# A change to a kernel

A Trainium2 kernel in raw Bass for eight cores. Each change is traced through the code before it is run; then its result is given, and at the end why.

## The inputs

The reference program's inputs, by name, type and shape, before any split over the cores:

~~~text
x: float32 [1, 16, 2048, 2048]
L0_conv_w: float32 [1, 16, 16]
L0_conv_qw1: float32 [1, 2048, 1, 2, 16]
L0_conv_qw2: float32 [1, 2048, 1, 2, 16]
L0_conv_kw1: float32 [1, 2048, 1, 2, 16]
L0_conv_kw2: float32 [1, 2048, 1, 2, 16]
L0_conv_qdd: float32 [1, 2048, 1, 16]
L0_conv_kdd: float32 [1, 2048, 1, 16]
L1_conv_qw1: float32 [1, 2048, 1, 2, 16]
L1_conv_qw2: float32 [1, 2048, 1, 2, 16]
L1_conv_kw1: float32 [1, 2048, 1, 2, 16]
L1_conv_kw2: float32 [1, 2048, 1, 2, 16]
L1_conv_qdd: float32 [1, 2048, 1, 16]
L1_conv_kdd: float32 [1, 2048, 1, 16]
L1_conv_w: float32 [1, 16, 16]
~~~

## The kernel

This version passes the check below.

~~~python
from contextlib import ExitStack
import concourse.bass as bass
from concourse import mybir
ALU = mybir.AluOpType
ACT = mybir.ActivationFunctionType
AX = mybir.AxisListType
F32 = mybir.dt.float32
P = 128
LAYERS = 2
RANK = 2
CORES = 8
TB = 128
SB = 2
MATS = TB
BATCHES = TB // MATS
PIECES = 1
SIDE = 128
PAIRS = SIDE // SB
GROUP = 8
GROUPS = SIDE // GROUP
GROUP_PAIRS = GROUP // SB
SLOTS = 4
ROUND = GROUP * SLOTS
ROUNDS = SIDE // ROUND
RINGS = 2
STAGES = 8
AHEAD = STAGES - RINGS
FIRSTS = RANK + 1
DEPTH = 3
WARMUPS = 9
PARTS = 2
PHASES = (("k", 0), ("q", 0), ("q", 1), ("k", 1))
def build(nc, x, base, q_factors, k_factors, out):
    STRIPS, HALVES = x.shape[:2]
    M = base.shape[2]
    FACTORS = FIRSTS + RANK * M
    E = P // M
    BLOCKS = STRIPS // PAIRS
    TILES = [(h, bl) for h in range(HALVES) for bl in range(BLOCKS)]
    STEPS = [(tile, p, r) for tile in range(len(TILES)) for p in range(len(PHASES)) for r in range(ROUNDS)]
    assert x.shape[2] == 1 and TB == SIDE
    def table_of(step):
        tile, p, r = STEPS[step]
        kind, layer = PHASES[p]
        return kind, layer, TILES[tile][kind == "k"], r
    first_step = {}
    for step in range(len(STEPS)):
        first_step.setdefault(table_of(step), step)
    fresh = [step for step in range(len(STEPS)) if first_step[table_of(step)] == step]
    again = [step for step in range(len(STEPS)) if step not in fresh]
    whole, early, late = range(ROUND), range(ROUND // 2), range(ROUND // 2, ROUND)
    dve_steps = (1, 3)
    items = {"dve": [(0, early)] + [(step, whole) for step in dve_steps]}
    items["pool"] = [(0, late)] + [(step, whole) for step in fresh if step and step not in dve_steps]
    with ExitStack() as ctx:
        def sb(name, shape):
            return ctx.enter_context(nc.sbuf_tensor(name, shape, F32))
        def sem(name):
            return ctx.enter_context(nc.semaphore(name))
        tiles_sb = [sb(f"tile{h}", [P, PAIRS, SIDE, SB]) for h in range(2)]
        ring = sb("ring", [P, RINGS, ROUND, M, E])
        table = sb("table", [P, STAGES, ROUND, M])
        ident = sb("ident", [P, P])
        same_e = sb("same_e", [P, E])
        same_m = sb("same_m", [P, M])
        base_sb = sb("base_sb", [P, LAYERS, M])
        warm = sb("warm", [P, 1])
        factors = {b: sb(f"{b}_factors", [P, DEPTH, ROUND, FACTORS]) for b in items}
        diags = {b: sb(f"{b}_diag", [P, ROUND, M]) for b in items}
        tables = nc.dram_tensor("tables", [len(fresh), P, ROUND, M], F32).ap()
        prod = ctx.enter_context(nc.psum_tensor("prod", [P, SLOTS, GROUP, P], F32))
        base_loaded = sem("base_loaded")
        x_loaded = [sem(f"x_loaded{c}") for c in range(GROUPS)]
        stored = [sem(f"stored{c}") for c in range(GROUPS)]
        factors_loaded = {b: [sem(f"{b}_factors_loaded{i}") for i in range(DEPTH)] for b in items}
        ident_zero = sem("ident_zero")
        ident_ready = sem("ident_ready")
        masks_ready = sem("masks_ready")
        base_ready = sem("base_ready")
        warmed = sem("warmed")
        multiplied_out = {b: sem(f"{b}_multiplied_out") for b in items}
        summed = {b: sem(f"{b}_summed") for b in items}
        built = {b: sem(f"{b}_built") for b in items}
        saved = [sem(f"saved{i}") for i in range(STAGES)]
        reloaded = [sem(f"reloaded{i}") for i in range(STAGES)]
        filled = {b: [sem(f"{b}_filled{i}") for i in range(RINGS)] for b in ("dve", "act")}
        first_filled = {b: sem(f"{b}_first_filled") for b in filled}
        multiplied = sem("multiplied")
        act_evac = sem("act_evac")
        dve_evac = sem("dve_evac")
        part_multiplied = sem("part_multiplied")
        part_added = sem("part_added")
        def group(tile, p, b):
            return (tile * len(PHASES) + p) * GROUPS + b
        def evacuated(tile, p, b):
            return (act_evac, dve_evac)[p % 2], (tile * 2 + p // 2) * GROUPS + b + 1
        own_es = {"dve": range(E // 2), "act": range(E // 2, E)}
        def wait_filled(eng, step):
            for b in ("dve", "act"):
                eng.wait_ge(filled[b][step % RINGS], step // RINGS + 1)
        def built_by(step, those):
            b = "dve" if (step, those) in items["dve"] else "pool"
            return built[b], items[b].index((step, those)) + 1
        def slot_count(some, step):
            return sum(s % STAGES == step % STAGES and s <= step for s in some)
        def saved_by(step):
            return saved[step % STAGES], slot_count(fresh, step) * 16
        def make(eng, b, i):
            step, those = items[b][i]
            kind, layer = table_of(step)[:2]
            count = len(those)
            sums = sum(2 if table_of(o)[0] == "q" else 1 for o, _ in items[b][:i])
            entries, diag = table[:, step % STAGES, those.start:those.stop, :], diags[b][:, :count, :]
            factor = factors[b][:, i % DEPTH, :count, :]
            first = factor[:, :, :RANK].rearrange("p r (f o) -> p r f o", o=1).broadcast_to([P, count, RANK, M])
            of_diag = factor[:, :, RANK:FIRSTS].broadcast_to([P, count, M])
            second = factor[:, :, FIRSTS:].rearrange("p r (f n) -> p r f n", f=RANK)
            eng.wait_ge(factors_loaded[b][i % DEPTH], (i // DEPTH + 1) * 16)
            if i:
                eng.wait_ge(built[b], i)
            eng.tensor_tensor(diag, same_m[:, :].rearrange("p (o n) -> p o n", o=1).broadcast_to([P, count, M]),
                              of_diag, ALU.mult).then_inc(multiplied_out[b], 1)
            eng.tensor_tensor(second, second, first, ALU.mult).then_inc(multiplied_out[b], 1)
            if kind == "q":
                eng.wait_ge(base_ready, 1)
                eng.wait_ge(multiplied_out[b], i * 2 + 1)
                eng.tensor_tensor(diag, diag, base_sb[:, layer, :].rearrange("p (o n) -> p o n", o=1).broadcast_to(
                    [P, count, M]), ALU.add).then_inc(summed[b], 1)
                sums += 1
            if step >= STAGES:
                wait_filled(eng, step - STAGES)
                if step - STAGES in fresh:
                    eng.wait_ge(*saved_by(step - STAGES))
            eng.wait_ge(multiplied_out[b], i * 2 + 2)
            eng.tensor_tensor(entries, second[:, :, 0, :], second[:, :, 1, :], ALU.add).then_inc(summed[b], 1)
            eng.wait_ge(summed[b], sums + 1)
            eng.tensor_tensor(entries, entries, diag, ALU.add).then_inc(built[b], 1)
        def ready_to_spread(eng, step, those):
            if step >= RINGS:
                tile, p, r = STEPS[step - RINGS]
                eng.wait_ge(multiplied, group(tile, p, r * SLOTS + SLOTS - 1) + 1)
            if step in fresh:
                eng.wait_ge(*built_by(step, those))
            else:
                eng.wait_ge(reloaded[step % STAGES], slot_count(again, step) * 16)
        def to_spread(step, those, e):
            return (ring[:, step % RINGS, those.start:those.stop, :, e],
                    table[:, step % STAGES, those.start:those.stop, :])
        def tile_of(tile, p, b):
            kind, layer = PHASES[p]
            buf = tiles_sb[(tile + 1 - layer) % 2]
            if kind == "k":
                return buf[:, b * GROUP_PAIRS:(b + 1) * GROUP_PAIRS, :, :]
            return buf[:, :, b * GROUP:(b + 1) * GROUP, :]
        def products(p, b):
            v = prod[:, b % SLOTS, :, :]
            if PHASES[p][0] == "k":
                return v.rearrange("p (a w) t -> p a t w", w=SB)
            return v.rearrange("p t (a w) -> p a t w", w=SB)
        part_pairs = GROUP_PAIRS // PARTS
        def in_parts(tile, p, b):
            return group(tile, p, b) >= group(len(TILES), 0, 0) - SLOTS
        def parts_of(b):
            first = (b - (GROUPS - SLOTS)) * PARTS + 1
            return [(first + i, slice(i * part_pairs, (i + 1) * part_pairs)) for i in range(PARTS)]
        block = ctx.enter_context(nc.Block())
        @block.sync
        def _(sp):
            def strips(of, tile, those):
                h, bl = TILES[tile]
                first = bl * PAIRS
                return of[first + those.start:first + those.stop, h, 0, :, :, :].rearrange("a p t w -> p a t w")
            def load_x(tile, c):
                those = slice(c * GROUP_PAIRS, (c + 1) * GROUP_PAIRS)
                sp.dma_start(tiles_sb[tile % 2][:, those, :, :], strips(x, tile, those)).then_inc(x_loaded[c], 16)
            def store(tile, c):
                first = c * GROUP_PAIRS
                if not in_parts(tile, 3, c):
                    sp.wait_ge(*evacuated(tile, 3, c))
                    sp.dma_start(strips(out, tile, slice(first, first + GROUP_PAIRS)), tile_of(tile, 3, c)
                                 ).then_inc(stored[c], 16)
                    return
                for n, part in parts_of(c):
                    sp.wait_ge(part_added, n)
                    sp.dma_start(strips(out, tile, slice(first + part.start, first + part.stop)),
                                 tile_of(tile, 3, c)[:, part, :, :]).then_inc(stored[c], 16)
            def load_factors(b, i):
                step, those = items[b][i]
                kind, layer, which, r = table_of(step)
                if i >= DEPTH:
                    sp.wait_ge(built[b], i - DEPTH + 1)
                dst = factors[b][:, i % DEPTH, :len(those), :].rearrange("p r f -> p (r f)")
                first = r * ROUND + those.start
                if kind == "q":
                    src = q_factors[layer, which, 0][:, first * FACTORS:(first + len(those)) * FACTORS]
                else:
                    first = (which * SIDE + first) // SB
                    src = k_factors[layer, first:first + len(those) // SB, 0, :, :].rearrange("a p f -> p a f")
                    dst = dst.rearrange("p (a f) -> p a f", f=SB * FACTORS)
                sp.dma_start(dst, src).then_inc(factors_loaded[b][i % DEPTH], 16)
            def save(step):
                for those in (early, late) if step == 0 else (whole,):
                    sp.wait_ge(*built_by(step, those))
                sp.dma_start(tables[fresh.index(step)], table[:, step % STAGES, :, :]
                             ).then_inc(saved[step % STAGES], 16)
            def reload(step):
                wait_filled(sp, step - STAGES)
                if step - STAGES in fresh:
                    sp.wait_ge(*saved_by(step - STAGES))
                origin = first_step[table_of(step)]
                sp.wait_ge(*saved_by(origin))
                sp.dma_start(table[:, step % STAGES, :, :], tables[fresh.index(origin)]
                             ).then_inc(reloaded[step % STAGES], 16)
            load_factors("dve", 0)
            load_factors("pool", 0)
            load_x(0, 0)
            load_factors("dve", 1)
            load_x(0, 1)
            load_factors("pool", 1)
            load_x(0, 2)
            sp.dma_start(base_sb[:, :, :], base.rearrange("l p n -> p l n")).then_inc(base_loaded, 16)
            load_x(0, 3)
            load_factors("dve", 2)
            load_x(0, 4)
            load_factors("pool", 2)
            for c in range(5, 9):
                load_x(0, c)
            load_factors("pool", 3)
            for c in range(9, GROUPS):
                load_x(0, c)
            for step, (tile, p, r) in enumerate(STEPS):
                if step in fresh:
                    save(step)
                later = step + AHEAD
                if later in again:
                    reload(later)
                elif (later, whole) in items["pool"] and items["pool"].index((later, whole)) > DEPTH:
                    load_factors("pool", items["pool"].index((later, whole)))
                if p == 3:
                    for c in range(r * SLOTS, (r + 1) * SLOTS):
                        if tile + 1 < len(TILES):
                            sp.wait_ge(multiplied, group(tile, p, c) + 1)
                            load_x(tile + 1, c)
                        store(tile, c)
            for c in range(GROUPS):
                sp.wait_ge(stored[c], (len(TILES) + (PARTS - 1) * in_parts(len(TILES) - 1, 3, c)) * 16)
        @block.gpsimd
        def _(pool):
            pool.memset(ident[:, :], 0.0).then_inc(ident_zero, 1)
            pool.wait_ge(ident_zero, 1)
            pool.affine_select(out=ident[:, :], in_=ident[:, :], compare_op=ALU.not_equal, fill=1.0,
                               base=0, pattern=[[-1, P]], channel_multiplier=1).then_inc(ident_ready, 1)
            pool.wait_ge(masks_ready, 2)
            for i in range(len(items["pool"])):
                make(pool, "pool", i)
        @block.vector
        def _(dve):
            def spread(step, those, es):
                ready_to_spread(dve, step, those)
                for e in es:
                    dst, src = to_spread(step, those, e)
                    last = dve.tensor_scalar(dst, src, same_e[:, e:e + 1], None, ALU.mult)
                last.then_inc(first_filled["dve"] if those == early else filled["dve"][step % RINGS], 1)
            def evacuate(tile, p, b):
                there = tile_of(tile, p, b)
                if in_parts(tile, p, b):
                    for n, part in parts_of(b):
                        dve.wait_ge(part_multiplied, n)
                        dve.tensor_tensor(there[:, part, :, :], products(p, b)[:, part, :, :], there[:, part, :, :],
                                          ALU.add).then_inc(part_added, 1)
                    return
                dve.wait_ge(multiplied, group(tile, p, b) + 1)
                dve.tensor_tensor(there, products(p, b), there, ALU.add).then_inc(dve_evac, 1)
            dve.wait_ge(ident_ready, 1)
            dve.tensor_reduce(same_m[:, :], ident[:, :].rearrange("p (m e) -> p m e", e=E), AX.X, ALU.add
                              ).then_inc(masks_ready, 1)
            dve.tensor_reduce(same_e[:, :], ident[:, :].rearrange("p (m e) -> p e m", e=E), AX.X, ALU.add
                              ).then_inc(masks_ready, 1)
            dve.wait_ge(masks_ready, 2)
            make(dve, "dve", 0)
            spread(0, early, own_es["dve"])
            spread(0, late, own_es["dve"])
            for step, (tile, p, r) in enumerate(STEPS):
                if step + 1 in dve_steps:
                    make(dve, "dve", dve_steps.index(step + 1) + 1)
                if step + 1 < len(STEPS):
                    spread(step + 1, whole, own_es["dve"])
                if step == 0:
                    dve.wait_ge(base_loaded, 16)
                    dve.tensor_tensor(base_sb[:, :, :], base_sb[:, :, :],
                                      same_m[:, :].rearrange("p (o n) -> p o n", o=1).broadcast_to([P, LAYERS, M]),
                                      ALU.add).then_inc(base_ready, 1)
                if p % 2:
                    if r == 0:
                        dve.wait_ge(*evacuated(tile, p - 1, GROUPS - 1))
                    for s in range(SLOTS):
                        evacuate(tile, p, r * SLOTS + s)
        @block.scalar
        def _(act):
            def spread(step, those, es):
                ready_to_spread(act, step, those)
                for e in es:
                    dst, src = to_spread(step, those, e)
                    last = act.activation(dst, src, ACT.Copy, scale=same_e[:, e:e + 1])
                last.then_inc(first_filled["act"] if those == early else filled["act"][step % RINGS], 1)
            def evacuate(tile, p, b):
                if p == 0 and tile:
                    act.wait_ge(stored[b], tile * 16)
                act.wait_ge(multiplied, group(tile, p, b) + 1)
                act.activation(tile_of(tile, p, b), products(p, b), ACT.Copy).then_inc(act_evac, 1)
            act.wait_ge(masks_ready, 2)
            act.activation(warm[:, :], same_e[:, :1], ACT.Copy).then_inc(warmed, 1)
            act.wait_ge(warmed, 1)
            spread(0, early, own_es["act"])
            spread(0, late, own_es["act"])
            for step, (tile, p, r) in enumerate(STEPS):
                if step + 1 < len(STEPS):
                    spread(step + 1, whole, own_es["act"])
                if p % 2 == 0:
                    for s in range(SLOTS):
                        evacuate(tile, p, r * SLOTS + s)
        @block.tensor
        def _(pe):
            pe.wait_ge(ident_ready, 1)
            for j in range(WARMUPS):
                pe.matmul(prod[:, SLOTS - 1, j % GROUP, :], ident[:, :], ident[:, :], start=True, stop=True)
            for step, (tile, p, r) in enumerate(STEPS):
                kind, layer = PHASES[p]
                src = tiles_sb[(tile + layer) % 2]
                for s in range(SLOTS):
                    b = r * SLOTS + s
                    g = group(tile, p, b)
                    if step == 0 and s == 0:
                        pe.wait_ge(first_filled["dve"], 1)
                        pe.wait_ge(first_filled["act"], 1)
                    elif s == 0 or (step == 0 and s * GROUP == late.start):
                        wait_filled(pe, step)
                    if g >= SLOTS:
                        pe.wait_ge(*evacuated(*divmod((g - SLOTS) // GROUPS, len(PHASES)), (g - SLOTS) % GROUPS))
                    if p == 0:
                        pe.wait_ge(x_loaded[b], tile * 16 + 16)
                    if p == 2:
                        pe.wait_ge(*evacuated(tile, 1, b))
                    for j in range(GROUP):
                        at = b * GROUP + j
                        cols = src[:, at // SB, :, at % SB] if kind == "k" else src[:, :, at, :]
                        last = pe.matmul(prod[:, s, j, :], ring[:, step % RINGS, s * GROUP + j, :, :].rearrange(
                            "p n e -> p (n e)"), cols, start=True, stop=True)
                        if in_parts(tile, p, b) and (j + 1) % (part_pairs * SB) == 0:
                            last.then_inc(part_multiplied, 1)
                    if not in_parts(tile, p, b):
                        last.then_inc(multiplied, 1)
def kernel(**inputs):
    import numpy as np
    import concourse.bacc as bacc
    from concourse.bass_utils import run_bass_kernel_spmd
    _, M, T, S = inputs["x"].shape
    E = P // M
    HALVES = T // E // TB
    STRIPS = S // CORES // SB
    arrays = [{} for _ in range(CORES)]
    nc = bacc.Bacc("TRN2", target_bir_lowering=False, num_devices=1)
    def dram(name, every):
        for core, a in enumerate(every):
            arrays[core][name] = a
        return nc.dram_tensor(name, every[0].shape, F32, kind="ExternalInput").ap()
    def layers(part):
        return np.stack([np.asarray(inputs[f"L{l}_conv_{part}"]) for l in range(LAYERS)]).squeeze()
    def own(a):
        return [np.ascontiguousarray(c) for c in a]
    xs = np.asarray(inputs["x"]).reshape(M, E, HALVES, BATCHES, MATS, CORES, STRIPS, SB)
    x = dram("x_tiles", own(xs.transpose(5, 6, 2, 3, 0, 1, 4, 7).reshape(CORES, STRIPS, HALVES, BATCHES, P, MATS, SB)))
    base = dram("base", [np.repeat(layers("w"), E, axis=1)] * CORES)
    def factors(kind):
        first = np.concatenate([layers(kind + "w1"), layers(kind + "dd")[:, :, None]], axis=2)
        second = layers(kind + "w2")
        first = first.transpose(3, 0, 1, 2)
        second = np.broadcast_to(second.reshape(1, *second.shape[:2], RANK * M), (*first.shape[:3], RANK * M))
        return np.concatenate([first, second], axis=3)
    q = factors("q").reshape(M, LAYERS, E, HALVES, PIECES, -1).transpose(1, 3, 4, 0, 2, 5)
    q_factors = dram("q_factors", [np.ascontiguousarray(q).reshape(LAYERS, HALVES, PIECES, P, -1)] * CORES)
    k = factors("k").reshape(M, LAYERS, CORES, STRIPS, PIECES, -1).transpose(2, 1, 3, 4, 0, 5)
    k_factors = dram("k_factors", own(np.repeat(k, E, axis=4)))
    out = nc.dram_tensor("out_tiles", x.shape, F32, kind="ExternalOutput").ap()
    build(nc, x, base, q_factors, k_factors, out)
    r = run_bass_kernel_spmd(nc, arrays, core_ids=list(range(CORES)))
    ys = np.stack([r.results[c]["out_tiles"] for c in range(CORES)])
    ys = ys.reshape(CORES, STRIPS, HALVES, BATCHES, M, E, MATS, SB).transpose(4, 5, 2, 3, 6, 0, 1, 7)
    return np.ascontiguousarray(ys).reshape(1, M, T, S)
~~~

## The check

Each version is built for the chip and then run in the instruction-level simulator with its race detector on. The run must end, and the outputs must be finite and agree with the reference within bounds. A version can fail by a data race, a semaphore race, a deadlock, NaN or inf, wrong values, a read of memory that it has not written, or a refusal by the build. The simulator fills memory that was never written with NaN and refuses most reads of bytes that still belong to an earlier tile.

## Change 1, to the kernel above

~~~diff
--- before.py
+++ after.py
@@ -19,14 +19,15 @@
 GROUP = 8
 GROUPS = SIDE // GROUP
 GROUP_PAIRS = GROUP // SB
-SLOTS = 4
-ROUND = GROUP * SLOTS
-ROUNDS = SIDE // ROUND
+STEP = 32
+STEP_GROUPS = STEP // GROUP
+STEP_PAIRS = STEP // SB
+ROUNDS = SIDE // STEP
+SLOTS = 3
 RINGS = 2
-STAGES = 8
-AHEAD = STAGES - RINGS
+K_SLOTS = 4
 FIRSTS = RANK + 1
-DEPTH = 3
+DEPTHS = {"dve": 2, "pool": 3}
 WARMUPS = 9
 PARTS = 2
 PHASES = (("k", 0), ("q", 0), ("q", 1), ("k", 1))
@@ -36,43 +37,54 @@
     FACTORS = FIRSTS + RANK * M
     E = P // M
     BLOCKS = STRIPS // PAIRS
+    PIECE = SIDE // E
+    PIECE_PAIRS = PIECE // SB
     TILES = [(h, bl) for h in range(HALVES) for bl in range(BLOCKS)]
     STEPS = [(tile, p, r) for tile in range(len(TILES)) for p in range(len(PHASES)) for r in range(ROUNDS)]
-    assert x.shape[2] == 1 and TB == SIDE
-    def table_of(step):
-        tile, p, r = STEPS[step]
-        kind, layer = PHASES[p]
-        return kind, layer, TILES[tile][kind == "k"], r
-    first_step = {}
-    for step in range(len(STEPS)):
-        first_step.setdefault(table_of(step), step)
-    fresh = [step for step in range(len(STEPS)) if first_step[table_of(step)] == step]
-    again = [step for step in range(len(STEPS)) if step not in fresh]
-    whole, early, late = range(ROUND), range(ROUND // 2), range(ROUND // 2, ROUND)
-    dve_steps = (1, 3)
-    items = {"dve": [(0, early)] + [(step, whole) for step in dve_steps]}
-    items["pool"] = [(0, late)] + [(step, whole) for step in fresh if step and step not in dve_steps]
+    K_STEPS = [step for step, (_, p, _) in enumerate(STEPS) if PHASES[p][0] == "k"]
+    assert x.shape[2] == 1 and TB == SIDE and STEP % PIECE == 0
+    early, late = range(STEP // 2), range(STEP // 2, STEP)
+    items = {
+        "dve": [("first", early)] + [("piece", (layer, bl)) for layer, bl in ((0, 0), (1, 0), (0, 1), (1, 1))],
+        "pool": [("first", late)] + [("rows", (h, layer, r)) for h in range(HALVES) for layer in range(LAYERS)
+                                     for r in range(ROUNDS)],
+    }
+    def chunks_of(step):
+        if step == 0:
+            return [("dve", range(0, 1)), ("act", range(1, 2)), ("dve", range(2, 3)), ("act", range(3, 4))]
+        tile, p, _ = STEPS[step - 1]
+        if p % 2 == 0:
+            return [("dve", range(0, 2)), ("dve", range(2, 4))]
+        if tile < BLOCKS:
+            return [("act", range(0, 3)), ("dve", range(3, 4))]
+        return [("act", range(0, 2)), ("pool", range(2, 3)), ("dve", range(3, 4))]
     with ExitStack() as ctx:
         def sb(name, shape):
             return ctx.enter_context(nc.sbuf_tensor(name, shape, F32))
         def sem(name):
             return ctx.enter_context(nc.semaphore(name))
         tiles_sb = [sb(f"tile{h}", [P, PAIRS, SIDE, SB]) for h in range(2)]
-        ring = sb("ring", [P, RINGS, ROUND, M, E])
-        table = sb("table", [P, STAGES, ROUND, M])
+        ring = sb("ring", [P, RINGS, STEP, M, E])
+        q_table = sb("q_table", [P, LAYERS, ROUNDS, STEP, M])
+        k_table = sb("k_table", [P, K_SLOTS, STEP, M])
+        pieces = sb("pieces", [P, 2, PIECE, M])
         ident = sb("ident", [P, P])
         same_e = sb("same_e", [P, E])
         same_m = sb("same_m", [P, M])
+        same_m_of_piece = sb("same_m_of_piece", [P, M])
         base_sb = sb("base_sb", [P, LAYERS, M])
         warm = sb("warm", [P, 1])
-        factors = {b: sb(f"{b}_factors", [P, DEPTH, ROUND, FACTORS]) for b in items}
-        diags = {b: sb(f"{b}_diag", [P, ROUND, M]) for b in items}
-        tables = nc.dram_tensor("tables", [len(fresh), P, ROUND, M], F32).ap()
+        largest = {"dve": PIECE, "pool": STEP}
+        factors = {b: sb(f"{b}_factors", [P, DEPTHS[b], largest[b], FACTORS]) for b in items}
+        diags = {b: sb(f"{b}_diag", [P, largest[b], M]) for b in items}
+        columns = nc.dram_tensor("columns", [LAYERS, BLOCKS, E, M, PIECE * M], F32).ap()
         prod = ctx.enter_context(nc.psum_tensor("prod", [P, SLOTS, GROUP, P], F32))
+        mask = ctx.enter_context(nc.psum_tensor("mask", [P, E], F32))
+        idle = ctx.enter_context(nc.psum_tensor("idle", [P, P], F32))
         base_loaded = sem("base_loaded")
         x_loaded = [sem(f"x_loaded{c}") for c in range(GROUPS)]
         stored = [sem(f"stored{c}") for c in range(GROUPS)]
-        factors_loaded = {b: [sem(f"{b}_factors_loaded{i}") for i in range(DEPTH)] for b in items}
+        factors_loaded = {b: [sem(f"{b}_factors_loaded{i}") for i in range(DEPTHS[b])] for b in items}
         ident_zero = sem("ident_zero")
         ident_ready = sem("ident_ready")
         masks_ready = sem("masks_ready")
@@ -81,10 +93,9 @@
         multiplied_out = {b: sem(f"{b}_multiplied_out") for b in items}
         summed = {b: sem(f"{b}_summed") for b in items}
         built = {b: sem(f"{b}_built") for b in items}
-        saved = [sem(f"saved{i}") for i in range(STAGES)]
-        reloaded = [sem(f"reloaded{i}") for i in range(STAGES)]
-        filled = {b: [sem(f"{b}_filled{i}") for i in range(RINGS)] for b in ("dve", "act")}
-        first_filled = {b: sem(f"{b}_first_filled") for b in filled}
+        saved = [sem(f"saved{i}") for i in range(LAYERS * BLOCKS)]
+        k_loaded = [sem(f"k_loaded{i}") for i in range(K_SLOTS)]
+        filled = {b: [sem(f"{b}_filled{i}") for i in range(RINGS)] for b in ("dve", "act", "pool")}
         multiplied = sem("multiplied")
         act_evac = sem("act_evac")
         dve_evac = sem("dve_evac")
@@ -94,66 +105,93 @@
             return (tile * len(PHASES) + p) * GROUPS + b
         def evacuated(tile, p, b):
             return (act_evac, dve_evac)[p % 2], (tile * 2 + p // 2) * GROUPS + b + 1
-        own_es = {"dve": range(E // 2), "act": range(E // 2, E)}
-        def wait_filled(eng, step):
-            for b in ("dve", "act"):
-                eng.wait_ge(filled[b][step % RINGS], step // RINGS + 1)
-        def built_by(step, those):
-            b = "dve" if (step, those) in items["dve"] else "pool"
-            return built[b], items[b].index((step, those)) + 1
-        def slot_count(some, step):
-            return sum(s % STAGES == step % STAGES and s <= step for s in some)
-        def saved_by(step):
-            return saved[step % STAGES], slot_count(fresh, step) * 16
+        def filled_by(step, slot):
+            b = next(b for b, slots in chunks_of(step) if slot in slots)
+            before = sum(o == b for s in range(step % RINGS, step, RINGS) for o, _ in chunks_of(s))
+            those = [slots for o, slots in chunks_of(step) if o == b]
+            return filled[b][step % RINGS], before + next(i for i, slots in enumerate(those) if slot in slots) + 1
+        def wait_spread(eng, step):
+            for _, slots in chunks_of(step):
+                eng.wait_ge(*filled_by(step, slots[0]))
+        def built_by(b, kind, what):
+            return built[b], items[b].index((kind, what)) + 1
+        def k_slot(step):
+            return K_STEPS.index(step) % K_SLOTS
+        def k_loads(step):
+            return K_STEPS.index(step) // K_SLOTS + (k_slot(step) > 0)
+        def table_of(step):
+            tile, p, r = STEPS[step]
+            kind, layer = PHASES[p]
+            return k_table[:, k_slot(step), :, :] if kind == "k" else q_table[:, layer, r, :, :]
+        def factor_dmas(b, i):
+            return E if items[b][i][0] == "piece" else 1
+        def factors_there(b, i):
+            depth = DEPTHS[b]
+            return factors_loaded[b][i % depth], sum(factor_dmas(b, o) for o in range(i % depth, i + 1, depth)) * 16
         def make(eng, b, i):
-            step, those = items[b][i]
-            kind, layer = table_of(step)[:2]
-            count = len(those)
-            sums = sum(2 if table_of(o)[0] == "q" else 1 for o, _ in items[b][:i])
-            entries, diag = table[:, step % STAGES, those.start:those.stop, :], diags[b][:, :count, :]
-            factor = factors[b][:, i % DEPTH, :count, :]
+            kind, what = items[b][i]
+            count = {"first": STEP // 2, "piece": PIECE, "rows": STEP}[kind]
+            sums = sum(2 if o == "rows" else 1 for o, _ in items[b][:i])
+            diag, factor = diags[b][:, :count, :], factors[b][:, i % DEPTHS[b], :count, :]
             first = factor[:, :, :RANK].rearrange("p r (f o) -> p r f o", o=1).broadcast_to([P, count, RANK, M])
             of_diag = factor[:, :, RANK:FIRSTS].broadcast_to([P, count, M])
             second = factor[:, :, FIRSTS:].rearrange("p r (f n) -> p r f n", f=RANK)
-            eng.wait_ge(factors_loaded[b][i % DEPTH], (i // DEPTH + 1) * 16)
+            same = same_m_of_piece if kind == "piece" else same_m
+            if kind == "first":
+                entries = k_table[:, 0, what.start:what.stop, :]
+            elif kind == "piece":
+                entries = pieces[:, i % 2, :, :]
+            else:
+                h, layer, r = what
+                entries = q_table[:, layer, r, :, :]
+            eng.wait_ge(*factors_there(b, i))
             if i:
                 eng.wait_ge(built[b], i)
-            eng.tensor_tensor(diag, same_m[:, :].rearrange("p (o n) -> p o n", o=1).broadcast_to([P, count, M]),
+            eng.tensor_tensor(diag, same[:, :].rearrange("p (o n) -> p o n", o=1).broadcast_to([P, count, M]),
                               of_diag, ALU.mult).then_inc(multiplied_out[b], 1)
             eng.tensor_tensor(second, second, first, ALU.mult).then_inc(multiplied_out[b], 1)
-            if kind == "q":
+            if kind == "piece" and i > 2:
+                eng.wait_ge(saved[i - 3], 16)
+            if kind == "rows":
                 eng.wait_ge(base_ready, 1)
                 eng.wait_ge(multiplied_out[b], i * 2 + 1)
                 eng.tensor_tensor(diag, diag, base_sb[:, layer, :].rearrange("p (o n) -> p o n", o=1).broadcast_to(
                     [P, count, M]), ALU.add).then_inc(summed[b], 1)
                 sums += 1
-            if step >= STAGES:
-                wait_filled(eng, step - STAGES)
-                if step - STAGES in fresh:
-                    eng.wait_ge(*saved_by(step - STAGES))
+                if h:
+                    wait_spread(eng, STEPS.index((h * BLOCKS - 1, PHASES.index(("q", layer)), r)))
             eng.wait_ge(multiplied_out[b], i * 2 + 2)
             eng.tensor_tensor(entries, second[:, :, 0, :], second[:, :, 1, :], ALU.add).then_inc(summed[b], 1)
             eng.wait_ge(summed[b], sums + 1)
             eng.tensor_tensor(entries, entries, diag, ALU.add).then_inc(built[b], 1)
-        def ready_to_spread(eng, step, those):
+        def ready_to_spread(eng, step, slots):
+            tile, p, r = STEPS[step]
             if step >= RINGS:
-                tile, p, r = STEPS[step - RINGS]
-                eng.wait_ge(multiplied, group(tile, p, r * SLOTS + SLOTS - 1) + 1)
-            if step in fresh:
-                eng.wait_ge(*built_by(step, those))
+                before = STEPS[step - RINGS]
+                eng.wait_ge(multiplied, group(*before[:2], before[2] * STEP_GROUPS + slots[-1]) + 1)
+            if step == 0:
+                eng.wait_ge(built["dve" if slots[-1] * GROUP < late.start else "pool"], 1)
+            elif PHASES[p][0] == "k":
+                eng.wait_ge(k_loaded[k_slot(step)], k_loads(step) * 32)
             else:
-                eng.wait_ge(reloaded[step % STAGES], slot_count(again, step) * 16)
-        def to_spread(step, those, e):
-            return (ring[:, step % RINGS, those.start:those.stop, :, e],
-                    table[:, step % STAGES, those.start:those.stop, :])
+                eng.wait_ge(*built_by("pool", "rows", (TILES[tile][0], PHASES[p][1], r)))
+        def matrices(slots):
+            return slice(slots.start * GROUP, slots.stop * GROUP)
+        def spread_e(step, slots, e):
+            return ring[:, step % RINGS, matrices(slots), :, e], table_of(step)[:, matrices(slots), :]
+        def spread_all(step, slots, of_e):
+            shape = [P, len(slots) * GROUP, M, E]
+            return (ring[:, step % RINGS, matrices(slots), :, :],
+                    table_of(step)[:, matrices(slots), :].rearrange("p j (n o) -> p j n o", o=1).broadcast_to(shape),
+                    of_e[:, :].rearrange("p (a b e) -> p a b e", a=1, b=1).broadcast_to(shape), ALU.mult)
         def tile_of(tile, p, b):
             kind, layer = PHASES[p]
             buf = tiles_sb[(tile + 1 - layer) % 2]
             if kind == "k":
                 return buf[:, b * GROUP_PAIRS:(b + 1) * GROUP_PAIRS, :, :]
             return buf[:, :, b * GROUP:(b + 1) * GROUP, :]
-        def products(p, b):
-            v = prod[:, b % SLOTS, :, :]
+        def products(tile, p, b):
+            v = prod[:, group(tile, p, b) % SLOTS, :, :]
             if PHASES[p][0] == "k":
                 return v.rearrange("p (a w) t -> p a t w", w=SB)
             return v.rearrange("p t (a w) -> p a t w", w=SB)
@@ -164,6 +202,27 @@
             first = (b - (GROUPS - SLOTS)) * PARTS + 1
             return [(first + i, slice(i * part_pairs, (i + 1) * part_pairs)) for i in range(PARTS)]
         block = ctx.enter_context(nc.Block())
+        def load_factors(eng, b, i):
+            kind, what = items[b][i]
+            if i >= DEPTHS[b]:
+                eng.wait_ge(built[b], i - DEPTHS[b] + 1)
+            there, loaded = factors[b][:, i % DEPTHS[b], :, :], factors_loaded[b][i % DEPTHS[b]]
+            if kind == "rows":
+                h, layer, r = what
+                eng.dma_start(there.rearrange("p r f -> p (r f)"),
+                              q_factors[layer, h, 0][:, r * STEP * FACTORS:(r + 1) * STEP * FACTORS]
+                              ).then_inc(loaded, 16)
+            elif kind == "first":
+                eng.dma_start(there[:, :len(what), :].rearrange("p (a w) f -> p a (w f)", w=SB),
+                              k_factors[0, what.start // SB:what.stop // SB, 0, :, :].rearrange("a p f -> p a f")
+                              ).then_inc(loaded, 16)
+            else:
+                layer, bl = what
+                for share in range(E):
+                    first = bl * PAIRS + share * PIECE_PAIRS
+                    some = k_factors[layer, first:first + PIECE_PAIRS, 0, :, :].rearrange("a (m e) f -> e m a f", e=E)
+                    eng.dma_start(there[share * M:(share + 1) * M, :, :].rearrange("p (a w) f -> p a (w f)", w=SB),
+                                  some[0]).then_inc(loaded, 16)
         @block.sync
         def _(sp):
             def strips(of, tile, those):
@@ -184,60 +243,62 @@
                     sp.wait_ge(part_added, n)
                     sp.dma_start(strips(out, tile, slice(first + part.start, first + part.stop)),
                                  tile_of(tile, 3, c)[:, part, :, :]).then_inc(stored[c], 16)
-            def load_factors(b, i):
-                step, those = items[b][i]
-                kind, layer, which, r = table_of(step)
-                if i >= DEPTH:
-                    sp.wait_ge(built[b], i - DEPTH + 1)
-                dst = factors[b][:, i % DEPTH, :len(those), :].rearrange("p r f -> p (r f)")
-                first = r * ROUND + those.start
-                if kind == "q":
-                    src = q_factors[layer, which, 0][:, first * FACTORS:(first + len(those)) * FACTORS]
-                else:
-                    first = (which * SIDE + first) // SB
-                    src = k_factors[layer, first:first + len(those) // SB, 0, :, :].rearrange("a p f -> p a f")
-                    dst = dst.rearrange("p (a f) -> p a f", f=SB * FACTORS)
-                sp.dma_start(dst, src).then_inc(factors_loaded[b][i % DEPTH], 16)
-            def save(step):
-                for those in (early, late) if step == 0 else (whole,):
-                    sp.wait_ge(*built_by(step, those))
-                sp.dma_start(tables[fresh.index(step)], table[:, step % STAGES, :, :]
-                             ).then_inc(saved[step % STAGES], 16)
-            def reload(step):
-                wait_filled(sp, step - STAGES)
-                if step - STAGES in fresh:
-                    sp.wait_ge(*saved_by(step - STAGES))
-                origin = first_step[table_of(step)]
-                sp.wait_ge(*saved_by(origin))
-                sp.dma_start(table[:, step % STAGES, :, :], tables[fresh.index(origin)]
-                             ).then_inc(reloaded[step % STAGES], 16)
-            load_factors("dve", 0)
-            load_factors("pool", 0)
+            def save(n):
+                layer, bl = items["dve"][n + 1][1]
+                sp.wait_ge(built["dve"], n + 2)
+                sp.dma_start(columns[layer, bl].rearrange("e m f -> (e m) f"),
+                             pieces[:, (n + 1) % 2, :, :].rearrange("p r n -> p (r n)")).then_inc(saved[n], 16)
+            def load_columns(i):
+                step = K_STEPS[i]
+                tile, p, r = STEPS[step]
+                what = PHASES[p][1], TILES[tile][1]
+                if i >= K_SLOTS:
+                    wait_spread(sp, K_STEPS[i - K_SLOTS])
+                sp.wait_ge(saved[items["dve"].index(("piece", what)) - 1], 16)
+                for half in range(STEP // PIECE):
+                    some = columns[what[0], what[1], r * (STEP // PIECE) + half]
+                    sp.dma_start(k_table[:, i % K_SLOTS, half * PIECE:(half + 1) * PIECE, :].rearrange("p r n -> p (r n)"),
+                                 some.rearrange("m (o f) -> m o f", o=1).broadcast_to([M, E, PIECE * M])
+                                 ).then_inc(k_loaded[i % K_SLOTS], 16)
+            load_factors(sp, "dve", 0)
+            load_factors(sp, "pool", 0)
             load_x(0, 0)
-            load_factors("dve", 1)
             load_x(0, 1)
-            load_factors("pool", 1)
-            load_x(0, 2)
+            load_factors(sp, "pool", 1)
             sp.dma_start(base_sb[:, :, :], base.rearrange("l p n -> p l n")).then_inc(base_loaded, 16)
-            load_x(0, 3)
-            load_factors("dve", 2)
-            load_x(0, 4)
-            load_factors("pool", 2)
-            for c in range(5, 9):
+            for c in range(2, 5):
                 load_x(0, c)
-            load_factors("pool", 3)
-            for c in range(9, GROUPS):
+            save(0)
+            for i in range(1, K_SLOTS):
+                load_columns(i)
+            load_x(0, 5)
+            load_x(0, 6)
+            load_factors(sp, "pool", 2)
+            for c in range(7, 12):
                 load_x(0, c)
+            load_factors(sp, "pool", 3)
+            for c in range(12, GROUPS):
+                load_x(0, c)
+            for n in range(1, LAYERS * BLOCKS):
+                load_factors(sp, "dve", n + 1)
+                if n == 1:
+                    load_factors(sp, "pool", 4)
+                    load_factors(sp, "pool", 5)
+                save(n)
+                if n == 1:
+                    for i in range(K_SLOTS, 2 * K_SLOTS):
+                        load_columns(i)
+                    for i in range(6, ROUNDS * LAYERS + 1):
+                        load_factors(sp, "pool", i)
             for step, (tile, p, r) in enumerate(STEPS):
-                if step in fresh:
-                    save(step)
-                later = step + AHEAD
-                if later in again:
-                    reload(later)
-                elif (later, whole) in items["pool"] and items["pool"].index((later, whole)) > DEPTH:
-                    load_factors("pool", items["pool"].index((later, whole)))
+                if step in K_STEPS:
+                    i = K_STEPS.index(step) + K_SLOTS
+                    if 2 * K_SLOTS <= i < len(K_STEPS):
+                        load_columns(i)
+                if p in (1, 2) and tile % BLOCKS == BLOCKS - 1 and tile + 1 < len(TILES):
+                    load_factors(sp, "pool", 1 + TILES[tile + 1][0] * LAYERS * ROUNDS + (p - 1) * ROUNDS + r)
                 if p == 3:
-                    for c in range(r * SLOTS, (r + 1) * SLOTS):
+                    for c in range(r * STEP_GROUPS, (r + 1) * STEP_GROUPS):
                         if tile + 1 < len(TILES):
                             sp.wait_ge(multiplied, group(tile, p, c) + 1)
                             load_x(tile + 1, c)
@@ -250,91 +311,100 @@
             pool.wait_ge(ident_zero, 1)
             pool.affine_select(out=ident[:, :], in_=ident[:, :], compare_op=ALU.not_equal, fill=1.0,
                                base=0, pattern=[[-1, P]], channel_multiplier=1).then_inc(ident_ready, 1)
-            pool.wait_ge(masks_ready, 2)
+            pool.wait_ge(masks_ready, 4)
             for i in range(len(items["pool"])):
                 make(pool, "pool", i)
+            for step in range(1, len(STEPS)):
+                for b, slots in chunks_of(step):
+                    if b == "pool":
+                        ready_to_spread(pool, step, slots)
+                        pool.tensor_tensor(*spread_all(step, slots, same_e)).then_inc(filled["pool"][step % RINGS], 1)
         @block.vector
         def _(dve):
-            def spread(step, those, es):
-                ready_to_spread(dve, step, those)
-                for e in es:
-                    dst, src = to_spread(step, those, e)
-                    last = dve.tensor_scalar(dst, src, same_e[:, e:e + 1], None, ALU.mult)
-                last.then_inc(first_filled["dve"] if those == early else filled["dve"][step % RINGS], 1)
+            def spread(step, at=None):
+                for i, (b, slots) in enumerate(chunks_of(step)):
+                    if b == "dve" and at in (None, i):
+                        ready_to_spread(dve, step, slots)
+                        dve.tensor_tensor(*spread_all(step, slots, mask)).then_inc(filled["dve"][step % RINGS], 1)
             def evacuate(tile, p, b):
                 there = tile_of(tile, p, b)
                 if in_parts(tile, p, b):
                     for n, part in parts_of(b):
                         dve.wait_ge(part_multiplied, n)
-                        dve.tensor_tensor(there[:, part, :, :], products(p, b)[:, part, :, :], there[:, part, :, :],
-                                          ALU.add).then_inc(part_added, 1)
+                        dve.tensor_tensor(there[:, part, :, :], products(tile, p, b)[:, part, :, :],
+                                          there[:, part, :, :], ALU.add).then_inc(part_added, 1)
                     return
                 dve.wait_ge(multiplied, group(tile, p, b) + 1)
-                dve.tensor_tensor(there, products(p, b), there, ALU.add).then_inc(dve_evac, 1)
+                dve.tensor_tensor(there, products(tile, p, b), there, ALU.add).then_inc(dve_evac, 1)
             dve.wait_ge(ident_ready, 1)
             dve.tensor_reduce(same_m[:, :], ident[:, :].rearrange("p (m e) -> p m e", e=E), AX.X, ALU.add
                               ).then_inc(masks_ready, 1)
             dve.tensor_reduce(same_e[:, :], ident[:, :].rearrange("p (m e) -> p e m", e=E), AX.X, ALU.add
                               ).then_inc(masks_ready, 1)
-            dve.wait_ge(masks_ready, 2)
+            dve.tensor_reduce(mask[:, :], ident[:, :].rearrange("p (m e) -> p e m", e=E), AX.X, ALU.add
+                              ).then_inc(masks_ready, 1)
+            dve.tensor_reduce(same_m_of_piece[:, :], ident[:, :].rearrange("p (e m) -> p m e", e=E), AX.X, ALU.add
+                              ).then_inc(masks_ready, 1)
+            dve.wait_ge(masks_ready, 4)
             make(dve, "dve", 0)
-            spread(0, early, own_es["dve"])
-            spread(0, late, own_es["dve"])
+            spread(0, at=0)
+            make(dve, "dve", 1)
+            spread(0, at=2)
+            dve.wait_ge(base_loaded, 16)
+            dve.tensor_tensor(base_sb[:, :, :], base_sb[:, :, :],
+                              same_m[:, :].rearrange("p (o n) -> p o n", o=1).broadcast_to([P, LAYERS, M]),
+                              ALU.add).then_inc(base_ready, 1)
             for step, (tile, p, r) in enumerate(STEPS):
-                if step + 1 in dve_steps:
-                    make(dve, "dve", dve_steps.index(step + 1) + 1)
-                if step + 1 < len(STEPS):
-                    spread(step + 1, whole, own_es["dve"])
-                if step == 0:
-                    dve.wait_ge(base_loaded, 16)
-                    dve.tensor_tensor(base_sb[:, :, :], base_sb[:, :, :],
-                                      same_m[:, :].rearrange("p (o n) -> p o n", o=1).broadcast_to([P, LAYERS, M]),
-                                      ALU.add).then_inc(base_ready, 1)
-                if p % 2:
-                    if r == 0:
-                        dve.wait_ge(*evacuated(tile, p - 1, GROUPS - 1))
-                    for s in range(SLOTS):
-                        evacuate(tile, p, r * SLOTS + s)
+                if p % 2 == 0:
+                    spread(step + 1)
+                    if (tile, p) == (0, 2) and r < LAYERS * BLOCKS - 1:
+                        make(dve, "dve", r + 2)
+                    continue
+                if r == 0:
+                    dve.wait_ge(*evacuated(tile, p - 1, GROUPS - 1))
+                for s in range(STEP_GROUPS):
+                    evacuate(tile, p, r * STEP_GROUPS + s)
+                    if s == 1 and step + 1 < len(STEPS):
+                        spread(step + 1)
         @block.scalar
         def _(act):
-            def spread(step, those, es):
-                ready_to_spread(act, step, those)
-                for e in es:
-                    dst, src = to_spread(step, those, e)
-                    last = act.activation(dst, src, ACT.Copy, scale=same_e[:, e:e + 1])
-                last.then_inc(first_filled["act"] if those == early else filled["act"][step % RINGS], 1)
+            def spread(step, at=None):
+                for i, (b, slots) in enumerate(chunks_of(step)):
+                    if b == "act" and at in (None, i):
+                        ready_to_spread(act, step, slots)
+                        for e in range(E):
+                            dst, src = spread_e(step, slots, e)
+                            last = act.activation(dst, src, ACT.Copy, scale=same_e[:, e:e + 1])
+                        last.then_inc(filled["act"][step % RINGS], 1)
             def evacuate(tile, p, b):
                 if p == 0 and tile:
                     act.wait_ge(stored[b], tile * 16)
                 act.wait_ge(multiplied, group(tile, p, b) + 1)
-                act.activation(tile_of(tile, p, b), products(p, b), ACT.Copy).then_inc(act_evac, 1)
-            act.wait_ge(masks_ready, 2)
+                act.activation(tile_of(tile, p, b), products(tile, p, b), ACT.Copy).then_inc(act_evac, 1)
+            load_factors(act, "dve", 1)
+            act.wait_ge(masks_ready, 4)
             act.activation(warm[:, :], same_e[:, :1], ACT.Copy).then_inc(warmed, 1)
             act.wait_ge(warmed, 1)
-            spread(0, early, own_es["act"])
-            spread(0, late, own_es["act"])
+            spread(0)
             for step, (tile, p, r) in enumerate(STEPS):
-                if step + 1 < len(STEPS):
-                    spread(step + 1, whole, own_es["act"])
                 if p % 2 == 0:
-                    for s in range(SLOTS):
-                        evacuate(tile, p, r * SLOTS + s)
+                    for s in range(STEP_GROUPS):
+                        evacuate(tile, p, r * STEP_GROUPS + s)
+                elif step + 1 < len(STEPS):
+                    spread(step + 1)
         @block.tensor
         def _(pe):
             pe.wait_ge(ident_ready, 1)
             for j in range(WARMUPS):
-                pe.matmul(prod[:, SLOTS - 1, j % GROUP, :], ident[:, :], ident[:, :], start=True, stop=True)
+                pe.matmul(idle[:, :], ident[:, :], ident[:, :], start=True, stop=True)
             for step, (tile, p, r) in enumerate(STEPS):
                 kind, layer = PHASES[p]
                 src = tiles_sb[(tile + layer) % 2]
-                for s in range(SLOTS):
-                    b = r * SLOTS + s
+                for s in range(STEP_GROUPS):
+                    b = r * STEP_GROUPS + s
                     g = group(tile, p, b)
-                    if step == 0 and s == 0:
-                        pe.wait_ge(first_filled["dve"], 1)
-                        pe.wait_ge(first_filled["act"], 1)
-                    elif s == 0 or (step == 0 and s * GROUP == late.start):
-                        wait_filled(pe, step)
+                    if s in [slots[0] for _, slots in chunks_of(step)]:
+                        pe.wait_ge(*filled_by(step, s))
                     if g >= SLOTS:
                         pe.wait_ge(*evacuated(*divmod((g - SLOTS) // GROUPS, len(PHASES)), (g - SLOTS) % GROUPS))
                     if p == 0:
@@ -344,7 +414,7 @@
                     for j in range(GROUP):
                         at = b * GROUP + j
                         cols = src[:, at // SB, :, at % SB] if kind == "k" else src[:, :, at, :]
-                        last = pe.matmul(prod[:, s, j, :], ring[:, step % RINGS, s * GROUP + j, :, :].rearrange(
+                        last = pe.matmul(prod[:, g % SLOTS, j, :], ring[:, step % RINGS, s * GROUP + j, :, :].rearrange(
                             "p n e -> p (n e)"), cols, start=True, stop=True)
                         if in_parts(tile, p, b) and (j + 1) % (part_pairs * SB) == 0:
                             last.then_inc(part_multiplied, 1)
~~~

### Trace

1. Hunks in order.
- Constants: `SLOTS` 4 to 3, `STEP = 32`, `K_SLOTS = 4`, `DEPTHS`, no `STAGES`.
- Items: dve gets "first" plus four "piece" items; pool gets "first" plus "rows"; `chunks_of` splits spreading over dve, act and pool.
- Buffers: `q_table`, `k_table`, `pieces`, `same_m_of_piece`, DRAM `columns`, PSUM `mask` and `idle`.
- Semaphores: `saved` (4), `k_loaded` (4), `filled` for three engines; `reloaded` and `first_filled` are gone.
- Helpers: `filled_by`, `wait_spread`, `k_loads`, `factors_there`, `make`, `ready_to_spread`, `spread_all`, `products(tile, p, b)`.
- SP: `save`, `load_columns`, a new prologue and loop.
- Pool, DVE, ACT: new spread order; DVE makes pieces 2 to 4 in tile 0, phase 2. PE: `g % SLOTS`, warmups into `idle`.

2. Shapes. `k_loads(step) * 32` matches two DMAs per column load, so STEP // PIECE = 2, PIECE = 16, E = 8, M = 16, FACTORS = 35. The literal piece list has blocks 0 and 1, so BLOCKS = 2. Within tile 0, step = 4p + r.

3. SBUF, bytes per partition: tiles 131072, ring 32768, q_table 16384, k_table 8192, pieces 2048, ident 512, same_e 32, same_m 64, same_m_of_piece 64, base_sb 128, warm 4, dve factors 4480, pool factors 13440, diags 1024 + 2048. The total is 212260. The Trainium skill's SBUF page gives 224 − 16, about 208 KiB. It fits by about 570 bytes, and rounding `warm` to 32 costs 28 more.

4. PSUM: prod is 3 × 4096 = 12288 bytes, banks 0 to 5. `mask` takes 32 bytes and `idle` 512. Could the warmups into `idle` meet the DVE write of `mask` in one bank? Both sides wait only for `ident_ready`. If each tensor starts its own bank, they are banks 6 and 7, exactly filling PSUM. The placement rule of raw `psum_tensor` is not in the printed lines, so this remains possible but unproved.

5. Operands. `spread_all` on DVE reads the table from SBUF and `mask` from PSUM, a single PSUM input, which the Trainium skill's PSUM page permits. Pool uses `same_e` in SBUF, so it touches no PSUM. The fp32 `tensor_reduce` into `mask` is a 4-byte write. All four masks are awaited by `masks_ready, 4` before use.

6. Piece layout. `there[share * M:(share + 1) * M]` puts m on partition share·16 + m. `same_m_of_piece` with `"p (e m) -> p m e"` is 1 at p % 16 == m, which agrees. `save` writes (e m) rows to `columns`; `load_columns` reads share r·2 + half and broadcasts each m over 8 partitions, which gives p = m·8 + e. The destination is [128, 256] and the source [16, 8, 256]: equal counts and order, but whether the builder wants equal shapes is not printed.

7. `k_loaded` counts. Index 1 (slot 1) needs 1·32; index 4 (slot 0) has k_loads 1 + 0 = 1, its first load; index 5 has 2. Each load after the first in a slot waits through `wait_spread` for spreads that awaited the previous full count. For slot 0's first load, `wait_spread(0)` protects the built step 0 table. These counts agree.

8. Startup on DVE: `make(dve, "dve", 0)`, `spread(0, at=0)`, `make(dve, "dve", 1)`, `spread(0, at=2)`, then base. Item 1's factors come from ACT's `load_factors(act, "dve", 1)`. built["dve"] becomes 2, and `save(0)` waits for exactly 2. Columns for steps 1 to 3 follow. PE step 0 awaits filled dve 1, act 1, dve 2, act 2 in slot order. Nothing is stuck here.

9. SP prologue against Pool. Pool items are 0 first, 1 to 4 rows (0, 0, r), 5 to 8 rows (0, 1, r). SP issues pool 0, 1, 2, 3. At n = 1 it issues dve 2 (needs built dve ≥ 1), pool 4 (built pool ≥ 2) and pool 5 (built pool ≥ 3). Pool can therefore make items 1 to 5, and built["pool"] reaches 6. Then comes `save(1)`: `sp.wait_ge(built["dve"], n + 2)`, i.e. 3. Pool 6, 7 and 8 are loaded only afterwards, in `for i in range(6, ROUNDS * LAYERS + 1)`.

10. Who raises built["dve"] to 3? Only `make(dve, "dve", 2)`. It stands in the DVE loop under `(tile, p) == (0, 2)` with r = 0, step 8, and after `spread(step + 1)`. Does `spread(9)` need anything that SP has not issued yet?
- `chunks_of(9)` looks at STEPS[8], p = 2, so both chunks are dve's.
- `ready_to_spread` for step 9, (0, 2, 1), kind q, layer 1, waits `built_by("pool", "rows", (0, 1, 1))`: index 6, so built["pool"] ≥ 7.
- Pool's item 6 waits `factors_there("pool", 6)`: slot 0, items 0, 3 and 6, so 48. Only items 0 and 3 have been loaded, giving 32.
- The item 6 load sits behind SP's wait for built["dve"] ≥ 3.

The ring closes: DVE waits for Pool, Pool for SP's DMA, SP for DVE's item 2. Both queues are in order, so neither can pass its wait.

11. Could another queue break it? ACT issues only dve item 1. SP's other `load_factors` call for Pool is in the main loop, after this prologue, and for h = 1 rows. Pool's spreading comes after all its makes. No other line issues pool item 6.

12. Does DVE get as far as step 8? Step 7's `spread(8)` needs item 5, built = 6, which is available. The evacuations of phase 1 need PE, whose tables for steps 4 to 7 are items 1 to 4. x loads all precede the `for n` loop. The loop is reached on every schedule.

13. Earlier races: ring reuse waits on `multiplied` up to `slots[-1]` of two steps back; prod reuse waits `evacuated` at g − 3, consistent with `g % SLOTS`; `pieces` slot reuse waits `saved[i - 3]`. No ordering gap appears before step 8.

14. Weighing: the three-way cycle at step 9's spread is certain on every schedule. The packing of `mask` with `idle` and the DMA shape mismatch are only possible and depend on unseen builder behaviour. The forecast is that the run stops with DVE, Pool and SP waiting on each other.

Verdict before the run: it deadlocks (chance of passing: 3 in 100).

### Result

The version deadlocked.

~~~text
DeadlockException: Deadlock detected!
simulate(): machine quiescent with 18 timeline(s) still parked — deadlock:
  core 0 I-100: parked on SemWait { wait: SyncWait { sync_type: semaphore, id: 147, ant_name: Some("dve_built"), wait_mode: sem_ge_imm, wait_value: Some(3), wait_reg: None }, receive_overhead_ns: 0 }
  core 0 I-1509: parked on SemWait { wait: SyncWait { sync_type: semaphore, id: 163, ant_name: Some("multiplied"), wait_mode: sem_ge_imm, wait_value: Some(37), wait_reg: None }, receive_overhead_ns: 8 }
  core 0 I-2417: parked on SemWait { wait: SyncWait { sync_type: semaphore, id: 158, ant_name: Some("dve_filled1"), wait_mode: sem_ge_imm, wait_value: Some(7), wait_reg: None }, receive_overhead_ns: 12 }
  core 0 I-608: parked on SemWait { wait: SyncWait { sync_type: semaphore, id: 135, ant_name: Some("pool_factors_loaded0"), wait_mode: sem_ge_imm, wait_value: Some(48), wait_reg: None }, receive_overhead_ns: 8 }
[cut]
~~~

## Trying a fix

Step 10 of the trace found this cycle. In the message, `dve_built` at 3 is SP's `save(1)`, and `pool_factors_loaded0` at 48 is Pool's item 6, whose load stands behind that save. Items 6 to 8 must be loaded before it.

~~~diff
--- before.py
+++ after.py
@@ -283,12 +283,10 @@
                 load_factors(sp, "dve", n + 1)
                 if n == 1:
-                    load_factors(sp, "pool", 4)
-                    load_factors(sp, "pool", 5)
+                    for i in range(4, ROUNDS * LAYERS + 1):
+                        load_factors(sp, "pool", i)
                 save(n)
                 if n == 1:
                     for i in range(K_SLOTS, 2 * K_SLOTS):
                         load_columns(i)
-                    for i in range(6, ROUNDS * LAYERS + 1):
-                        load_factors(sp, "pool", i)
             for step, (tile, p, r) in enumerate(STEPS):
                 if step in K_STEPS:
~~~

The new waits need `built["pool"]` at 2 to 6, and Pool reaches 6 from items already loaded. `spread(9)` to `spread(11)` then find counts 7 to 9, and DVE makes items 2 to 4 for the three saves. Counts and buffer space stay as they were. The remaining risk is a fault in code the first run never reached: columns for later tiles, the second half's q tables, or Pool's spreads. Recounting their waits showed no gap, so a pass is likely. Chance of passing: 88 in 100.

The patched version passed the check.

The run confirms that moving the loads of items 6 to 8 ahead of `save(1)` cures the fault; the patched version was not run on a chip. The cause's "Items 6 to 8 must be loaded before it" is too strong: `spread(9)` needs only item 6, item 7 is due before `save(2)` and item 8 before `save(3)`. The moved loads put waits for `pool_built` of at most 6 ahead of `save(1)`. They do not hold it longer, since DVE's item 2, which it waits for, already stands behind `pool_built` ≥ 7. DVE's own wait is not in the printed part of the message. The printed `dve_filled1` at 7 is PE's wait for the first chunk of `spread(9)`, which fits DVE being stopped there.

## Why change 1 failed

The rule comes from the code: each engine's stream passes its waits in program order, so a load that a wait's producer depends on, if it is issued from the same stream as the wait, has to be issued before that wait. Before the change, SP's prologue held no save; the saves and the later loads stood in one loop, in the order of the steps that use them. The same waits would hang a chip (not run).

The trace in hindsight. The trace's forecast was right, and by the real cause: steps 9 and 10 decided it and hold. The SBUF sum of step 3 recounts to 212260, leaving about 570 bytes.

Steps 4 and 6 left two points to unseen builder behaviour. The patched version keeps both places, `mask` beside `idle` and the broadcast column DMA, so its pass settles that the build accepts them and the detector finds no conflict there. A simulator pass leaves the chip's side of the PSUM placement open.

To carry over. When loads and waits in one queue are reordered, take each wait and find the instruction that raises it. Then follow everything that instruction's queue must pass first, through other queues too, and check that none of it needs something that the waiting queue issues only after that wait.
